# A change to a kernel

A Trainium2 kernel in raw Bass. Each change is traced through the code before it is run; then its result is given, and at the end why.

## The inputs

From the reference program:

~~~python
kernel_name = 'mk_decoder_postln_d2_seqx_r8_49f7e9'
~~~

The reference program's inputs, by name, type and shape:

~~~text
x: float32 [8, 56, 256]
ctx_2048: float32 [8, 1500, 256]
mask_BxS2_ik0: int32 [8, 1500]
L0_attn_Wq: float32 [256, 2048]
L0_attn_bq: float32 [2048]
L0_attn_Wk: float32 [256, 2048]
L0_attn_bk: float32 [2048]
L0_attn_Wv: float32 [256, 2048]
L0_attn_bv: float32 [2048]
L0_attn_Wo: float32 [2048, 256]
L0_attn_bo: float32 [256]
L0_xattn_Wq: float32 [256, 256]
L0_xattn_bq: float32 [256]
L0_xattn_Wkv: float32 [256, 512]
L0_xattn_bkv: float32 [512]
L0_xattn_Wp: float32 [256, 256]
L0_xattn_bp: float32 [256]
L0_ffn_w1: float32 [256, 256]
L0_ffn_w3: float32 [256, 256]
L0_ffn_w2: float32 [256, 256]
L0_ffn_wr: float32 [8, 256]
L1_attn_Wq: float32 [256, 256]
L1_attn_bq: float32 [256]
L1_attn_Wk: float32 [256, 256]
L1_attn_bk: float32 [256]
L1_attn_Wv: float32 [256, 256]
L1_attn_bv: float32 [256]
L1_attn_Wo: float32 [256, 256]
L1_attn_bo: float32 [256]
L1_xattn_Wq: float32 [256, 256]
L1_xattn_bq: float32 [256]
L1_xattn_Wk: float32 [256, 256]
L1_xattn_bk: float32 [256]
L1_xattn_Wv: float32 [256, 256]
L1_xattn_bv: float32 [256]
L1_xattn_Wo: float32 [256, 256]
L1_xattn_bo: float32 [256]
L1_xattn_ln_gamma: float32 [256]
L1_xattn_ln_beta: float32 [256]
L1_xattn_residual_scale: float32 []
L1_ffn_gate_weight: float32 [8, 256]
L1_ffn_gate_up_weights: float32 [8, 352, 256]
L1_ffn_down_weights: float32 [8, 256, 176]
L1_ffn_shared_gate_up: float32 [704, 256]
L1_ffn_shared_down: float32 [256, 352]
~~~

## The kernel

This version passes the check below. Parts that the changes do not touch are left out, as marked.

~~~python
import functools
from contextlib import ExitStack
import numpy as np
import concourse.bass as bass
from concourse import mybir
from concourse.alu_op_type import AluOpType as ALU
F32 = mybir.dt.float32
BF16 = mybir.dt.bfloat16
F16 = mybir.dt.float16
I16 = mybir.dt.int16
I32 = mybir.dt.int32
U32 = mybir.dt.uint32
ACT = mybir.ActivationFunctionType
AX = mybir.AxisListType
B, T, D, S = 8, 56, 256, 1500
TOKENS = B * T
# ... lines 17 to 19 left out
KEYS = B * S
KP = 125
KT = KEYS // KP
H = 16
HD = D // H
# ... lines 25 to 28 left out
E, F, FS = 8, 176, 352
UNIT = 2 * KP
V_STEP = 2
UNITS = KEYS // UNIT
PAIRS = H // 2
BLOCK = 500
BLOCKS = KEYS // BLOCK
# ... lines 36 to 38 left out
CUTS = 5
# ... lines 40 to 52 left out
class Core:
    def __init__(self, nc, ctx):
        self.nc, self.ctx = nc, ctx
# ... lines 56 to 68 left out
    def sems(self, prefix, names):
        return {n: self.sem(f"{prefix}_{n}") for n in names.split()}
def linker(engine, sem, before=0):
# ... lines 72 to 79 left out
def keep_busy(nc, k, bank, n):
    for _ in range(n):
# ... lines 82 to 86 left out
        last = nc.vector.bn_stats(k.stats[:, t, :], k.sum[:, t, :])
    link(last)
    for t in range(TT):
        last = nc.vector.bn_aggr(k.mv[:, t, :], k.stats[:, t, :])
# ... lines 91 to 94 left out
        last = nc.vector.tensor_scalar(k.x_tok[:, t, :], k.sum[:, t, :], k.mv[:, t, 0:1],
                                       k.rstd[:, t:t + 1], ALU.subtract, ALU.mult)
# ... lines 97 to 102 left out
def transpose_rows(nc, k, out, rows):
    for c in range(C2):
        for t in range(TT):
            last = nc.tensor.transpose(out[:, c, t * TP:(t + 1) * TP],
                                       rows[:, t, c * 128:(c + 1) * 128], k.ident[0:TP, 0:TP])
    return last
def norm_tensor(nc, pe, k, s, xT_psum, spare=None, fill=20):
    if spare is not None:
# ... lines 111 to 115 left out
def attention_tensor(nc, pe, k, s, score_operands, value_product, sc, pt, o, spare=None):
    for g in range(GROUPS + 3):
# ... lines 118 to 144 left out
        if spare is not None:
            keep_busy(nc, k, spare, 2)
def attention_vector(nc, dve, k, s, add_term, sc):
# ... lines 148 to 152 left out
    for g in range(GROUPS + 1):
# ... lines 154 to 162 left out
        if g >= 1:
# ... lines 164 to 168 left out
            nc.vector.tensor_tensor(k.prob[:, i % 2], k.expo[:, i % 2],
                                    bcast(k.row[:, i % 2, 8:12].unsqueeze(2), [TP, 4, TP]),
                                    ALU.mult).then_inc(s["p_ready"], 1)
def attention_scalar(nc, act, k, s, pt, o, place_output):
    for g in range(GROUPS + 3):
        if g < GROUPS:
# ... lines 175 to 177 left out
            for j in range(4):
                last = nc.scalar.activation(k.expo[:, g % 2, j], k.shift[:, g % 2, j], ACT.Exp,
# ... lines 180 to 193 left out
def attention_buffers(nc, ctx, k):
    buffer = lambda name: ctx.enter_context(nc.sbuf_tensor(f"{name}_{k.phase}", [TP, 2, 4, TP], F32))
    k.shift, k.expo, k.prob, k.probT = buffer("shift"), buffer("expo"), buffer("prob"), buffer("probT")
    k.row = ctx.enter_context(nc.sbuf_tensor(f"row_{k.phase}", [TP, 2, 12], F32))
def layer0_attention(nc, k, d):
    k.phase = "a0"
    with ExitStack() as ctx:
        sb = lambda n, sh, dt=F32: ctx.enter_context(nc.sbuf_tensor(n, sh, dt))
# ... lines 202 to 211 left out
        attention_buffers(nc, ctx, k)
# ... lines 213 to 215 left out
        ps = ctx.enter_context(nc.psum_tensor("a0_ps", [128, 8, 512], F32))
# ... lines 217 to 220 left out
        with nc.Block() as block:
            @block.sync
            def _(sp):
                sp.dma_start(k.x_T[:], d["x_T"].rearrange("(c p) n -> p c n", p=128)).then_inc(s["x"], 16)
                for i in range(4):
                    of = slice(i * 4 * DH0, (i + 1) * 4 * DH0)
                    for n, name in enumerate(("a0_Wq", "a0_Wk")):
                        sp.dma_start(w[:, n, :, of], d[name].rearrange("(c p) n -> p c n", p=128)[:, :, of])\
# ... lines 229 to 239 left out
            def _(pool):
# ... lines 241 to 271 left out
            def _(pe):
# ... lines 273 to 316 left out
            def _(act):
# ... lines 318 to 334 left out
            def _(dve):
# ... lines 336 to 356 left out
def load_keys(sp, k, pair, chunk):
    at = slice(chunk * CHUNK, (chunk + 1) * CHUNK)
    for side in range(2):
        h = 2 * pair + side
        for j, part in enumerate(K_PARTS):
            if part is not None:
                row = 64 * side + 16 * j
                sp.dma_start(k.kx[row:row + 16, pair % 2, at], k.k_parts[part, h * HD:(h + 1) * HD, at])\
                    .then_inc(k.kx_loaded[pair % 2][chunk], 16)
TIMES = (PAIRS + 1) * BLOCKS + LAG
SIDE_FROM, SIDE_EARLY, SIDE_LATE, SIDE_HALVES = 2, 42, 6, 7
# ... lines 368 to 378 stand in the diff
    late, early = T - PAIRS * BLOCKS, SIDE_HALVES * (T - SIDE_FROM)
    if 0 <= early < EARLY_PARTS:
        return list(range(early, min(early + SIDE_HALVES, EARLY_PARTS)))
    if 0 <= late < 4 * SIDE_LATE:
        return [EARLY_PARTS + late]
    return []
def folded_pair(T):
    pair, at = divmod(second(T) - BLOCKS - 2, BLOCKS)
    return pair if at == 0 and 0 <= pair < PAIRS - 1 else None
def steps(T):
# ... lines 389 to 395 stand in the diff
        if T < FIRST_PASS:
            for _ in range(SIDE_PLACES.get((what, i), 0)):
                if sides:
                    yield "side", sides.pop(0)
        elif (what, i) == LATE_SIDE_PLACE and sides:
            yield "side", sides.pop(0)
    if folded_pair(T) is not None:
        yield "fold", folded_pair(T)
def ring_places():
# ... lines 405 to 413 stand in the diff
    at["fold", PAIRS - 1] = n
    return at
def taken_counts(place):
    kind = {n: what[0] for what, n in place.items()}
    kind.update({n + 1: "pair" for what, n in place.items() if what[0] == "pair"})
    counts, done = [], {"taken": 0, "placed": 0}
    for n in range(place["fold", PAIRS - 1] + 1):
        by = "placed" if kind[n] in ("maxima", "fold") else "taken"
# ... lines 422 to 424 left out
def ring_banks(place):
    wide = min(n for what, n in place.items() if what[0] in ("pair", "one", "mixed") and what[1] >= FIRST_PASS)
    banks, before, last = [], [], {}
    for n in range(place["fold", PAIRS - 1] + 1):
        banks.append(n % 4 if n < wide else n % 3)
        before.append(last.get(banks[n]))
        last[banks[n]] = n
    return banks, before
def layer0_cross_attention(nc, k, d):
    with ExitStack() as ctx:
        sb = lambda n, sh, dt=F32: ctx.enter_context(nc.sbuf_tensor(n, sh, dt))
        SLOTS = 6
        IN_LOOP = 6
        ROUNDS = UNITS // IN_LOOP
        VALUES_AT, KEYS_AHEAD = 3, 6
        kx = k.kx
        kv_w, bias_rows = k.kv_w, k.kv_bias_rows
        ones = sb("c0_ones", [KP, KP], BF16)
        rows = sb("c0_rows", [128, 3, C2, UNIT])
# ... lines 444 to 469 left out
        q_mixed = k.x_T[:].rearrange("p c n -> p (c n)")[:, 0:PAIRS * 64].bitcast(F16)\
            .rearrange("p (a n) -> p a n", n=128)
        ones_row = sb("c0_onesrow", [16, BLOCK], F16)
        top = sb("c0_top", [128, 2, 7, BLOCKS])
        row = sb("c0_row", [128, 3, 7])
        row_parts = sb("c0_rowparts", [128, 2, 3, 8], F16)
        offset = sb("c0_offset", [KP, TOKENS], F16)
        total = sb("c0_total", [KP, 32])
        fold = sb("c0_fold", [128, 2 * (HD + 1)])
        late = lambda np_, at, n: values[0:np_, KT * D // 2 + at:KT * D // 2 + at + n]
        expo = late(KP, 0, 5376).rearrange("p (s a n) -> p s a n", s=SLOTS, a=2)
        probs = late(KP, 5376, 2688).bitcast(F16).rearrange("p (s a n) -> p s a n", s=SLOTS, a=2)
# ... lines 482 to 494 left out
        side_k = k_back_all[:, 0:K_SLOTS * C2 * UNIT].rearrange("p (s c n) -> p s c n", s=K_SLOTS, c=C2)
        side_v = halves_all[0:KP, 0:V_SLOTS * H * (HD + 1)]\
            .rearrange("p (s h e) -> p s h e", s=V_SLOTS, e=HD + 1)
        ps = ctx.enter_context(nc.psum_tensor("c0_ps", [128, 8, 512], F32))
        cs = k.sems("b0", "ones ones_row l0 l1 l2 kv k_max v_unit v_seen v_read k_scale k_inv k_int k_float k_back hi lo kT "
# ... lines 500 to 506 stand in the diff
        kd = k.k_parts
        turned = ps[:, 6:8, :].bitcast(F16).rearrange("p b (i c j n) -> p b i c j n", i=2, c=C2, j=2)
        q_ps = ps[0:TP, 6:8, :].rearrange("p b (t n) -> p (b t) n", n=D)
        q_turned = ps[:, 6:8, :].bitcast(F16)[:, :, 0:C2 * TOKENS].rearrange("p i (c n) -> p i c n", c=C2)
        side_loaded = s["side_l0"], s["side_l1"], s["side_l2"]
# ... lines 512 to 514 left out
        pv = ps[:, 3, 0:TOKENS]
        place = ring_places()
        taken = taken_counts(place)
        ring_bank, ring_before = ring_banks(place)
        ring = lambda n: ps[:, ring_bank[n], :]
        wide = HD + 1
        def rounds(engine, step, flush=lambda r: None, after={}):
# ... lines 522 to 530 left out
        def behind(work, r, u, lag):
            if u >= lag:
                work(r, u - lag)
            elif not (isinstance(r, int) and r == 0):
                work(r - 1, u - lag + IN_LOOP)
        def wait_unit(engine, sem, r, u, lag=0, per_unit=1):
# ... lines 537 to 539 left out
        with nc.Block() as block:
            @block.sync
            def _(sp):
                def load_unit(m):
                    before = m - ROW_SLOTS
                    if before >= SIDE_EARLY:
                        sp.wait_ge(s["given"], place["side", 4 * before + 3] + 1)
                    elif before >= 0:
                        sp.wait_ge(s["v_given"], 2 * before + 2)
                    sp.dma_start(rows[:, m % ROW_SLOTS], ctx_src[:, :, m * UNIT:(m + 1) * UNIT])\
                        .then_inc(side_loaded[m % ROW_SLOTS], 16)
                def max_rows_of_ones(slot, third):
                    blocks = BLOCKS // 3
                    at = slice(third * blocks * BLOCK, (third + 1) * blocks * BLOCK)
                    for side in range(2):
                        row = 64 * side + MAX_ROW
                        sp.dma_start(kx[row:row + 16, slot, at].rearrange("p (b n) -> p b n", n=BLOCK),
                                     bcast(ones_row[:].unsqueeze(1), [16, blocks, BLOCK])).then_inc(s["kx_ones"], 16)
                def load(r, u):
                    wait_unit(sp, cs["kv"], r, u, 3)
                    sp.dma_start(rows[:, u % 3], ctx_src[:, :, bass.ds(r * (IN_LOOP * UNIT) + u * UNIT, UNIT)])\
                        .then_inc(loaded[u % 3], 16)
                def store(r, u):
                    if u % 2 == 0:
                        return
                    wait_unit(sp, cs["placed"], r, u)
# ... lines 566 to 578 left out
                def load_queries():
                    sp.wait_ge(cs["q_stored"], 16)
                    for side in range(2):
                        for j, part in enumerate(Q_PARTS):
                            if part is not None:
# ... lines 584 to 621 left out
                for T in range(TIMES):
                    load_in_first_pass(T)
                    for part in side_halves(T):
# ... lines 625 to 629 left out
                        else:
                            sp.wait_ge(s["taken"], taken[place["side", part]][1])
# ... lines 632 to 642 left out
                    if T == 2 * BLOCKS:
                        load_projection()
                    if 0 <= second(T) < PAIRS * BLOCKS:
                        pair, at = divmod(second(T), BLOCKS)
                        if at % (BLOCKS // CHUNKS) == BLOCKS // CHUNKS - 1 and pair + 2 < PAIRS:
                            sp.wait_ge(s["scored2"], pair * KT + (at + 1) * TILES_PER_BLOCK)
                            load_keys(sp, k, pair + 2, at // (BLOCKS // CHUNKS))
# ... lines 650 to 654 left out
            def _(pool):
# ... lines 656 to 664 left out
                def low(r, u):
# ... lines 666 to 668 left out
                def step(r, u):
                    behind(scale_back, r, u, 1)
                    behind(low, r, u, 1)
                def flush(r):
                    behind(scale_back, r, 0, 1)
                    behind(low, r, 0, 1)
                rounds(pool, step, flush)
                for i in range(4):
                    pool.wait_ge(s["const"], i + 1)
                    of = slice((i % 2) * wide, (i % 2 + 1) * wide)
                    nc.gpsimd.affine_select(out=fold[:, of], in_=fold[:, of], compare_op=ALU.not_equal, fill=1.0,
# ... lines 680 to 686 left out
                link = linker(pool, s["vlink"])
# ... lines 688 to 696 left out
                    at = v_rows[:, i * V_STEP:(i + 1) * V_STEP, :]
                    nc.gpsimd.tensor_tensor(at, at, bcast(v_inv.unsqueeze(1), [KP, V_STEP, D]), ALU.mult)\
                        .then_inc(cs["v_times"], 1)
                    pool.wait_ge(cs["v_times"], i + 1)
                for group in range(KT // 16):
                    sum_values(group)
# ... lines 703 to 708 stand in the diff
            def _(pe):
                keep_busy(nc, k, ps[:, 7, :], 15)
                pe.wait_ge(cs["ones"], 1)
                def project(r, u):
                    pe.wait_ge(loaded[u % 3], r * 32 + (u // 3 + 1) * 16)
                    wait_unit(pe, cs["k_int"], r, u, 3)
                    wait_unit(pe, cs["v_read"], r, u, 3)
                    for kv in range(2):
                        of = slice(kv * D, (kv + 1) * D)
                        bank = ps[0:KP, 2 * (u % 3) + kv, :]
                        nc.tensor.matmul(bank.rearrange("p (j n) -> p j n", j=2), ones[:],
                                         bcast(bias_rows[:, of].unsqueeze(1), [KP, 2, D]),
                                         start=True, stop=False, skip_group_check=True)
                        for j in range(2):
                            for c in range(C2):
                                last = nc.tensor.matmul(bank[:, j * D:(j + 1) * D],
                                                        rows[:, u % 3, c, j * KP:(j + 1) * KP],
                                                        kv_w[:, c, of], start=False, stop=(c == C2 - 1),
                                                        skip_group_check=True)
                    last.then_inc(cs["kv"], 1)
                def turn(r, u):
                    wait_unit(pe, cs["lo"], r, u)
                    wait_unit(pe, cs["placed"], r, u, 2)
# ... lines 732 to 761 left out
                def ring_free(n):
                    if ring_before[n] is not None:
                        by, count = taken[ring_before[n]]
                        pe.wait_ge(s[by], count)
                def keys_loaded(T):
                    pair, at = divmod(T, BLOCKS)
                    if at % (BLOCKS // CHUNKS) == 0:
                        pe.wait_ge(k.kx_loaded[pair % 2][at // (BLOCKS // CHUNKS)],
                                   (pair // 2 + 1) * 16 * CHUNK_LOADS)
                def first(T, t, a, n):
                    pair, at = divmod(T, BLOCKS)
                    of, q0 = slice(64 * a, 64 * a + 64), 64 * a + t * 128
                    nc.tensor.matmul(ring(n)[:, 0:BLOCK], qx[of, pair, q0:q0 + 128],
                                     kx[of, pair % 2, at * BLOCK:(at + 1) * BLOCK],
                                     start=True, stop=True).then_inc(s["given"], 1)
                def both_heads(T, t):
                    n = place["pair", T, t]
                    own, other = ring_before[n], ring_before[n + 1]
                    if own is not None and (other is None or other < own or taken[own][0] != taken[other][0]):
                        ring_free(n)
# ... lines 782 to 798 stand in the diff
                    ring_free(n)
                    for t in range(3):
                        nc.tensor.matmul(ring(n)[MAX_ROW:MAX_ROW + 3, t * 128:(t + 1) * 128],
                                         row_parts[:, pair % 2, :, t], k.ident_h[:], start=True, stop=True)
                        nc.tensor.matmul(ring(n)[64 + MAX_ROW:64 + MAX_ROW + 3, 64 + t * 128:64 + (t + 1) * 128],
                                         row_parts[:, pair % 2, :, 4 + t], k.ident_h[:], start=True, stop=True)
                    nc.tensor.matmul(ring(n)[MAX_ROW:MAX_ROW + 3, 384:448], row_parts[:, pair % 2, :, 3],
                                     k.ident_h[:, 0:64], start=True, stop=True)
                    nc.tensor.matmul(ring(n)[64 + MAX_ROW:64 + MAX_ROW + 3, 0:64], row_parts[:, pair % 2, :, 3],
                                     k.ident_h[:, 64:128], start=True, stop=True).then_inc(s["given"], 1)
                def side(part):
# ... lines 810 to 815 left out
                    if part < EARLY_PARTS:
                        bank, done = ps[:, 4 + 2 * kind + half, :], s["v_given" if kind else "k_given"]
                        if m == 0 and kind == 1:
                            pe.wait_ge(cs["placed"], UNITS)
                        if m > 0:
                            pe.wait_ge(s["v_taken" if kind else "k_taken"], 2 * (m - 1) + half + 1)
                    else:
                        n = place["side", part]
                        bank, done = ring(n), s["given"]
                        ring_free(n)
                    for c in range(C2):
                        if kind == 0:
                            last = nc.tensor.matmul(bank[:, 0:UNIT],
                                                    side_w[:, 0, c, half * 128:(half + 1) * 128],
                                                    rows[:, a, c, :], start=(c == 0), stop=(c == C2 - 1))
                        else:
                            last = nc.tensor.matmul(bank[0:KP, 0:D],
                                                    rows[:, a, c, half * KP:(half + 1) * KP],
                                                    side_w[:, 1, c, :], start=(c == 0), stop=(c == C2 - 1))
                    last.then_inc(done, 1)
                def score(n):
                    pair, tile = divmod(n, KT)
                    if tile == 0:
                        pe.wait_ge(s["placed"], taken[place["maxima", pair]][1])
                    if n >= 2:
                        pe.wait_ge(s["exp"], n - 1)
                    keys = slice(tile * KP, (tile + 1) * KP)
                    for a in range(2):
                        of = slice(64 * a, 64 * a + 64)
                        last = nc.tensor.matmul(ps[0:KP, 4 + 2 * (n % 2) + a, 0:TOKENS], kx[of, pair % 2, keys],
                                                qx[of, pair, :], start=True, stop=True)
                    last.then_inc(s["scored2"], 1)
                def total_product(b):
                    pair, at = divmod(b, KT // 2)
                    pe.wait_ge(s["exp"], 2 * b + 2)
                    if at == 0 and pair > 0:
# ... lines 852 to 860 stand in the diff
                    for g in range(4):
                        n, h = 2 * b + g // 2, 2 * pair + g % 2
                        last = nc.tensor.matmul(ps[32 * g:32 * g + HD, 3, 0:TOKENS],
                                                v_steps[:, n % KT, h * HD:(h + 1) * HD],
                                                probs[:, n % SLOTS, g % 2, :], start=False, stop=True,
                                                skip_group_check=True)
                    if at % 8 == 7:
                        if b == 7:
                            pe.wait_ge(s["vlink"], 7 * (KT // 16))
                        for g in range(4):
                            h = 2 * pair + g % 2
                            last = nc.tensor.matmul(ps[32 * g:32 * g + HD, 3, 0:TOKENS],
                                                    v_sums[:, at // 8, g // 2, h * HD:(h + 1) * HD], offset[:],
                                                    start=False, stop=True, skip_group_check=True)
                    last.then_inc(s["pv"], 1)
                def fold_groups(pair):
                    n = place["fold", pair]
                    pe.wait_ge(s["pv_sb"], pair + 1)
                    ring_free(n)
                    for t in range(TT):
                        last = nc.tensor.matmul(ring(n)[0:TP, t * 2 * wide:(t + 1) * 2 * wide],
                                                groups_out[:, pair % 2, t * TP:(t + 1) * TP], fold[:],
                                                start=True, stop=True)
                    last.then_inc(s["given"], 1)
# ... lines 885 to 890 left out
                pe.wait_ge(s["q_mixed"], 2)
                for T in range(TIMES):
                    if T < PAIRS * BLOCKS:
                        keys_loaded(T)
                    if T == BLOCKS + LAG:
                        pe.wait_ge(s["k_taken"], 2 * SIDE_EARLY)
                        pe.wait_ge(s["v_taken"], 2 * SIDE_EARLY)
                    n = second(T) * TILES_PER_BLOCK
# ... lines 899 to 908 stand in the diff
                            side(i)
                        elif what == "score":
                            score(n + i)
                        elif what == "total" and n // 2 + i >= PRODUCT_LAG:
                            total_product(n // 2 + i - PRODUCT_LAG)
                        elif what == "value" and n // 2 + i >= PRODUCT_LAG:
                            value_product(n // 2 + i - PRODUCT_LAG)
                        elif what == "fold":
# ... lines 917 to 924 left out
                pe.wait_ge(s["ctx"], 1)
                transpose_rows(nc, k, ps[:, 0:2, 0:TOKENS], ctx_rows).then_inc(s["ctxT"], 1)
                pe.wait_ge(s["ctxT_sb"], 1)
# ... lines 928 to 935 left out
            def _(dve):
                nc.vector.memset(ones[:], 0.0).then_inc(cs["vlink"], 1)
                dve.wait_ge(cs["vlink"], 1)
# ... lines 939 to 943 left out
                nc.vector.memset(total[:], 0.0).then_inc(s["qx_zero"], 1)
                dve.wait_ge(cs["vzero"], 1)
                def highest_value(r, u):
                    first = r * (2 * IN_LOOP) + 2 * u
                    wait_unit(dve, cs["v_read"], r, u)
                    wait_unit(dve, cs["v_seen"], r, u, 1)
                    nc.vector.tensor_reduce(v_unit[:], v_rows[:, bass.ds(first, 2), :].rearrange(
# ... lines 951 to 995 left out
                def clear_mixed():
                    nc.vector.memset(q_mixed.bitcast(F32), 0.0).then_inc(s["qx_zero"], 1)
                def mix_queries():
                    dve.wait_ge(s["qx_zero"], 4)
                    dve.wait_ge(s["qx"], 16 * 6)
                    nc.vector.tensor_copy(q_mixed[0:64, :, 0:64], qx[0:64, :, 384:448]).then_inc(s["q_mixed"], 1)
                    nc.vector.tensor_copy(q_mixed[64:128, :, 64:128], qx[64:128, :, 0:64]).then_inc(s["q_mixed"], 1)
                rounds(dve, quantise, flush, {(0, 0): query, (1, 0): clear_mixed, (1, 5): mix_queries})
                nc.vector.memset(total[:, HD:HD + 1], 1.0).then_inc(s["side_ones"], 1)
                nc.vector.memset(offset[:], -ROUND_AT).then_inc(s["side_ones"], 1)
                def highest(n, pair, tile, at):
                    dve.wait_ge(s["given"], n + 1)
                    nc.vector.tensor_reduce(top[:, pair % 2, tile, at:at + 1], ring(n)[:, 0:BLOCK], AX.X, ALU.max)\
                        .then_inc(s["taken"], 1)
                def last_maximum(pair):
                    T = (pair + 1) * BLOCKS - 1
                    return max(place["mixed", T, 0], place["one", T, 0], place["one", T, 1], place["pair", T, 2] + 1)
                def cut_maxima(pair, step):
                    parts = row_parts[:, pair % 2, :, 0:7]
                    if step > 0:
                        dve.wait_ge(s["link"], (CUTS - 1) * pair + CUT_AFTER[step])
                    if step == 0:
                        last = nc.vector.tensor_reduce(row[:, 1, :], top[:, pair % 2], AX.X, ALU.max)
                    elif step == 1:
                        last = nc.vector.tensor_scalar(parts[:, 0, :], row[:, 1, :], -UNSCALE, None, ALU.mult)
                    elif step < 4:
                        last = nc.vector.scalar_tensor_tensor(row[:, 0, :] if step == 2 else parts[:, 1, :],
                                                              row[:, 1, :], -UNSCALE, parts[:, 0, :],
                                                              ALU.mult, ALU.subtract)
                    else:
                        last = nc.vector.tensor_tensor(parts[:, 2, :], row[:, 0, :], parts[:, 1, :], ALU.subtract)
                    last.then_inc(s["rows"] if step == CUTS - 1 else s["link"], 1)
# ... lines 1028 to 1039 left out
                def take_side(part):
# ... lines 1041 to 1048 left out
                    else:
                        n = place["side", part]
                        dve.wait_ge(s["given"], n + 1)
                        bank, done = ring(n), s["taken"]
# ... lines 1053 to 1066 left out
                for T in range(TIMES):
                    pair, at = divmod(T, BLOCKS)
                    cut = 0
                    if T == VALUES_AT:
                        value_scale()
                    for what, i in steps(T):
# ... lines 1073 to 1090 stand in the diff
                            cut_maxima(PAIRS - 1, step)
                dve.wait_ge(s["placed"], taken[place["fold", PAIRS - 1]][1])
                link = linker(dve, s["tail"])
                dve.wait_ge(s["w"], 32)
                link(nc.vector.tensor_tensor(k.res[:], k.x_tok[:], bcast(bias.unsqueeze(1), [TP, TT, D]),
                                             ALU.add))
# ... lines 1097 to 1100 left out
                nc.vector.tensor_tensor(
                    ctx_rows.rearrange("p t (g n) -> p g t n", g=PAIRS),
                    scaled.rearrange("p g t a e -> p g t (a e)"),
                    bcast(k.v_scale[0:TP, :].rearrange("p (g n) -> p g n", g=PAIRS).unsqueeze(2),
                          [TP, PAIRS, TT, 2 * HD]), ALU.mult).then_inc(s["ctx"], 1)
# ... lines 1106 to 1108 left out
            def _(act):
# ... lines 1110 to 1119 left out
                def high(r, u):
# ... lines 1121 to 1123 left out
                def place_keys(r, u):
                    slot, at = (u // 2) % 3, slice((u % 2) * UNIT, (u % 2 + 1) * UNIT)
# ... lines 1126 to 1128 left out
                    nc.scalar.activation(
                        parts[:, slot, :, :, at].rearrange("p i c (j n) -> p (i c) j n", j=2),
                        turned[:, u % 2, :, :, :, 0:KP].rearrange("p i c j n -> p (i c) j n"),
                        ACT.Copy).then_inc(cs["placed"], 1)
                def step(r, u):
# ... lines 1134 to 1138 left out
                    behind(high, r, u, 1)
                def flush(r):
                    for u in range(3):
# ... lines 1142 to 1144 left out
                        if u == 0:
                            behind(high, r, u, 1)
# ... lines 1147 to 1170 left out
                def place_maxima(pair):
                    n = place["maxima", pair]
                    act.wait_ge(s["given"], n + 1)
                    for a in range(2):
                        at = slice(64 * a + MAX_ROW, 64 * a + MAX_ROW + 3)
                        last = nc.scalar.activation(qx[at, pair, :], ring(n)[at, 0:TOKENS], ACT.Copy)
                    last.then_inc(s["placed"], 1)
                def take_fold(pair):
                    n = place["fold", pair]
                    act.wait_ge(s["given"], n + 1)
                    nc.scalar.activation(out[:, pair].rearrange("p t a e -> p (t a e)"),
                                         ring(n)[0:TP, 0:TT * 2 * wide], ACT.Copy).then_inc(s["placed"], 1)
                def take_groups(pair):
                    act.wait_ge(s["pv"], (pair + 1) * (KT // 2))
                    if pair >= 2:
                        act.wait_ge(s["placed"], taken[place["fold", pair - 2]][1])
                    nc.scalar.activation(groups_out[:, pair % 2, :], pv, ACT.Copy).then_inc(s["pv_sb"], 1)
                def exponentials(n):
                    act.wait_ge(s["scored2"], n + 1)
# ... lines 1190 to 1196 stand in the diff
                    for what, i in steps(T):
                        if what == "side" and i < EARLY_PARTS and i // 2 % 2 == 0:
                            j = 2 * (i // 4) + i % 2
                            if 0 <= j - KEYS_AHEAD < KT // V_STEP:
                                value_steps(j - KEYS_AHEAD)
                            take_side_keys(j)
                        elif what == "maxima":
                            place_maxima(i)
                        elif what == "score":
# ... lines 1206 to 1209 left out
                        elif what == "fold":
# ... lines 1211 to 1213 left out
                act.wait_ge(s["ctxT"], 1)
                nc.scalar.activation(ctx_T, ps[:, 0:2, 0:TOKENS], ACT.Copy).then_inc(s["ctxT_sb"], 1)
# ... lines 1216 to 1227 left out
        last = nc.vector.max(r[:, t, 16:24], r[:, t, 0:8])
    link(last)
    for t in range(TT):
        last = nc.vector.max_index(k.route_at[:, t, :], r[:, t, 16:24], r[:, t, 0:8])
# ... lines 1232 to 1244 left out
def layer0_mlp(nc, k, d):
    with ExitStack() as ctx:
        sb = lambda n, sh, dt=F32: ctx.enter_context(nc.sbuf_tensor(n, sh, dt))
# ... lines 1248 to 1252 left out
        mixed = sb("f0_mixed", [128, C2, E])
        y_sb = sb("f0_y", [TP, TT, D])
        ps = ctx.enter_context(nc.psum_tensor("f0_ps", [128, 8, 512], F32))
        s = k.sems("f0", "wr w1 w3 w2 layer1 logits shifted exp gates h1 h1_sb h2 h2_sb mixed mixed_sb y link zero iota " + NORM_SEMS)
        logits = ps[0:TP, 0, 0:TT * E].rearrange("p (t e) -> p t e", e=E)
        h2_ps = ps[0:TP, 3:5, :].rearrange("p b (t n) -> p (b t) n", n=D)
        with nc.Block() as block:
            @block.sync
            def _(sp):
# ... lines 1262 to 1267 left out
            def _(pool):
# ... lines 1269 to 1273 left out
            def _(pe):
# ... lines 1275 to 1302 left out
                last.then_inc(s["mixed"], 1)
                pe.wait_ge(s["mixed_sb"], 1)
                pe.wait_ge(s["w2"], 16)
                for c in range(C2):
                    last = nc.tensor.matmul(ps[0:E, 6, 0:D], mixed[:, c, :], w[:, 2, c, :],
# ... lines 1308 to 1311 left out
            def _(act):
                act.wait_ge(s["shifted"], 1)
                nc.scalar.activation(k.route[:, :, 8:16], k.route[:, :, 0:8], ACT.Exp).then_inc(s["exp"], 1)
# ... lines 1315 to 1320 left out
            def _(dve):
# ... lines 1322 to 1327 left out
                dve.wait_ge(s["exp"], 1)
                route_choose(nc, link, k, gates[:], True, s["gates"])
                dve.wait_ge(s["mixed"], 1)
                nc.vector.tensor_copy(mixed[:], ps[:, 5, 0:C2 * E].rearrange("p (c e) -> p c e", e=E))\
# ... lines 1332 to 1335 left out
def layer1_attention(nc, k, d):
    k.phase = "a1"
    with ExitStack() as ctx:
        sb = lambda n, sh, dt=F32: ctx.enter_context(nc.sbuf_tensor(n, sh, dt))
# ... lines 1340 to 1346 left out
        place = sb("a1_place", [TP, TP])
        o_rows = sb("a1_o", [TP, TT, D])
        o_T = sb("a1_oT", [128, C2, TOKENS])
        attention_buffers(nc, ctx, k)
        ps = ctx.enter_context(nc.psum_tensor("a1_ps", [128, 8, 512], F32))
# ... lines 1352 to 1357 left out
        with nc.Block() as block:
            @block.sync
            def _(sp):
# ... lines 1361 to 1365 left out
            def _(pool):
# ... lines 1367 to 1372 left out
                nc.gpsimd.tensor_copy(place[:], place_i[:]).then_inc(s["mask"], 1)
# ... lines 1374 to 1378 left out
                for h in range(H):
                    nc.gpsimd.tensor_scalar(term[:, h, :], place[:], float(-(T - 1)), float(np.float32(slopes[h])),
# ... lines 1381 to 1390 left out
            def _(pe):
# ... lines 1392 to 1425 left out
            def _(act):
# ... lines 1427 to 1442 left out
            def _(dve):
# ... lines 1444 to 1468 left out
        last = nc.scalar.activation(q_heads[:, 1, h, :], q_T[:, 1, :], ACT.Copy, scale=k.head_mask[:, h:h + 1])
    return last
def layer1_cross_attention(nc, k, d):
    with ExitStack() as ctx:
        sb = lambda n, sh, dt=F32: ctx.enter_context(nc.sbuf_tensor(n, sh, dt))
# ... lines 1474 to 1484 left out
        sums = sb("c1_sums", [T, 4, H])
# ... lines 1486 to 1488 left out
        ps = ctx.enter_context(nc.psum_tensor("c1_ps", [128, 8, 512], F32))
# ... lines 1490 to 1501 left out
        with nc.Block() as block:
            @block.sync
            def _(sp):
                for n in range(4, 2 * B):
                    sp.wait_ge(s["pv"], (n - 3) * HALF_TILES)
# ... lines 1507 to 1509 left out
            def _(pe):
# ... lines 1511 to 1518 left out
                def score(n, group, c):
                    b, i = divmod(n, TILES)
                    half, at = divmod(i, HALF_TILES)
                    of, heads = slice(32 * group, 32 * group + 32), slice(2 * group, 2 * group + 2)
# ... lines 1523 to 1543 left out
                def product(n):
                    b, i = divmod(n, TILES)
                    pe.wait_ge(s["exp"], n + 1)
# ... lines 1547 to 1555 left out
                    last.then_inc(s["pv"], 1)
# ... lines 1557 to 1564 left out
                def merge(b):
                    pe.wait_ge(s["rows"], b + 1)
# ... lines 1567 to 1593 left out
            def _(act):
# ... lines 1595 to 1601 left out
                def keep(b):
                    act.wait_ge(s["pv"], b * TILES + TILES)
# ... lines 1604 to 1611 left out
                for n in range(KT):
# ... lines 1613 to 1615 left out
                    nc.scalar.activation(probs[:, n % PROBS], clipped[:, n % CLIPPED], ACT.Exp)\
                        .then_inc(s["exp"], 1)
# ... lines 1618 to 1627 left out
            def _(dve):
# ... lines 1629 to 1640 left out
                def normalise(b):
# ... lines 1642 to 1647 left out
                    total = turned[:, :, HD]
# ... lines 1649 to 1655 left out
                    nc.vector.tensor_tensor(
                        out[:].rearrange("p (h e) -> p h e", e=HD), turned[:, :, 0:HD],
                        bcast(sums[:, 1, :].unsqueeze(2), [T, H, HD]), ALU.mult).then_inc(s["rows"], 1)
# ... lines 1659 to 1694 left out
EC = E * F // 128
# ... lines 1696 to 1726 left out
    tiles = slice(half * HALF_TILES, (half + 1) * HALF_TILES)
# ... lines 1728 to 1745 left out
        at = (n - EC) * 128
        sp.dma_start(wd[0:size(n), n, :], d["f1_Sd"][at:at + size(n), :]).then_inc(loaded, 16)
EXPERT_LOADS = 6 + SC
def layer1_experts(nc, k, d):
    with ExitStack() as ctx:
# ... lines 1751 to 1758 left out
        ps = ctx.enter_context(nc.psum_tensor("f1_ps", [128, 8, 512], F32))
        s = k.sems("f1", "logits shifted exp gates gT gT_sb sel select up silu mid inner down link "
# ... lines 1761 to 1763 left out
        with nc.Block() as block:
            @block.sync
            def _(sp):
# ... lines 1767 to 1770 left out
            def _(pool):
# ... lines 1772 to 1779 left out
            def _(pe):
# ... lines 1781 to 1786 left out
                def up(n):
# ... lines 1788 to 1791 left out
                    of = sgu if n >= EC else wgu
# ... lines 1793 to 1810 left out
                def down(n):
                    pe.wait_ge(s["inner"], n + 1)
                    for t in range(TT):
                        last = nc.tensor.matmul(y[:, t, :], inner[0:size(n), n % 2, t * TP:(t + 1) * TP],
                                                wd[0:size(n), n, :], start=(n == 0 and t % 2 == 0), stop=True,
                                                skip_group_check=True)
# ... lines 1817 to 1823 left out
            def _(act):
                act.wait_ge(s["shifted"], 1)
                nc.scalar.activation(k.route[:, :, 8:16], k.route[:, :, 0:8], ACT.Exp).then_inc(s["exp"], 1)
# ... lines 1827 to 1837 left out
            def _(dve):
# ... lines 1839 to 1842 left out
                dve.wait_ge(s["exp"], 1)
# ... lines 1844 to 1860 left out
def program(nc, k, d, phases=99):
    ctx = k.ctx
# ... lines 1863 to 1891 left out
    with ExitStack() as cross, ExitStack() as own:
        for n, sublayer in enumerate(sublayers[:phases]):
# ... lines 1894 to 1900 left out
            if n == 1:
                k.v_scale = cross.enter_context(nc.sbuf_tensor("v_scale", [KP, D], F32))
                k.kx = cross.enter_context(nc.sbuf_tensor("kx", [128, 2, KEYS], F16))
# ... lines 1904 to 1956 left out
~~~

## The check

Each version is built for the chip and then run in the instruction-level simulator with its race detector on. The run must end, and the outputs must be finite and agree with the reference within bounds. A version can fail by a data race, a semaphore race, a deadlock, NaN or inf, wrong values, a read of memory that it has not written, or a refusal by the build. The simulator fills memory that was never written with NaN and refuses most reads of bytes that still belong to an earlier tile.

## Change 1, to the kernel above

~~~diff
--- before.py
+++ after.py
@@ -368,11 +368,12 @@
 EARLY_PARTS = 4 * SIDE_EARLY
 K_SLOTS, V_SLOTS, ROW_SLOTS = 3, 5, 3
 FIRST_PASS = BLOCKS + LAG
-SIDE_PLACES = {("pair", 2): 4, ("one", 1): 3}
+SIDE_PLACES = {("low", 0): 4, ("pair", 2): 3}
 LATE_SIDE_PLACE = "pair", 0
-FIRST_ORDER = (("pair", 0), ("pair", 2), ("one", 0), ("mixed", 0), ("one", 1))
-ORDER = (("one", 0), ("one", 1), ("total", 0), ("mixed", 0), ("score", 0), ("score", 1), ("pair", 0), ("total", 1),
-         ("pair", 2), ("score", 2), ("value", 0), ("value", 1), ("score", 3))
+FIRST_ORDER = (("pair", 0), ("low", 0), ("high", 0), ("pair", 2))
+ORDER = (("pair", 0), ("total", 0), ("low", 0), ("score", 0), ("score", 1), ("pair", 2), ("total", 1), ("high", 0),
+         ("score", 2), ("value", 0), ("value", 1), ("score", 3))
+FILLS = "pair", "low", "high"
 def second(T):
     return T - (BLOCKS + LAG)
 def side_halves(T):
@@ -389,7 +390,7 @@
     scoring, again = T < PAIRS * BLOCKS, 0 <= second(T) < PAIRS * BLOCKS
     sides = side_halves(T)
     for what, i in FIRST_ORDER if T < FIRST_PASS else ORDER:
-        if what in ("pair", "one", "mixed") and scoring or what in ("score", "total", "value") and again:
+        if what in FILLS and scoring or what in ("score", "total", "value") and again:
             yield what, i
         if (what, i) == ("pair", 0) and T % BLOCKS == 1 and 0 < T // BLOCKS <= PAIRS:
             yield "maxima", T // BLOCKS - 1
@@ -405,9 +406,15 @@
     at, n = {}, 0
     for T in range(TIMES):
         for what, i in steps(T):
-            if what in ("pair", "one", "mixed"):
+            if what == "pair":
                 at[what, T, i] = n
-                n += 2 if what == "pair" else 1
+                n += 2
+            elif what == "low":
+                at["one", T, 1], at["mixed", T, 0] = n, n + 1
+                n += 2
+            elif what == "high":
+                at["one", T, 0] = n
+                n += 1
             elif what in ("maxima", "fold") or what == "side" and i >= EARLY_PARTS:
                 at[what, i] = n
                 n += 1
@@ -500,7 +507,7 @@
                    "placed stored vlink vzero v_reduced v_scale v_inv v_times v_int v_steps "
                    "q_load q q_link q_halves q_turned q_out q_stored")
         s = k.sems("c0", "side_w side_l0 side_l1 side_l2 k_given k_taken k_st0 k_st1 k_st2 v_given v_taken v_st0 v_st1 v_st2 v_st3 v_st4 side_ones qx qx_zero q_mixed kx_ones w const "
-                   "given taken placed rows link scored2 exp rounded vlink pv pv_sb tail ctx ctxT ctxT_sb y "
+                   "given taken placed low totals rows link scored2 exp rounded vlink pv pv_sb tail ctx ctxT ctxT_sb y "
                    + NORM_SEMS)
         loaded = [cs["l0"], cs["l1"], cs["l2"]]
         ctx_src = d["ctx_T"].rearrange("(c p) n -> p c n", p=128)
@@ -703,6 +710,8 @@
                 k.clear_sems(pool)
                 for n in range(PAIRS * KT):
                     pool.wait_ge(s["exp"], n + 1)
+                    if n >= SLOTS:
+                        pool.wait_ge(s["pv"], (n - SLOTS) // 2 + 1)
                     nc.gpsimd.tensor_scalar(probs[:, n % SLOTS], expo[:, n % SLOTS], ROUND_AT, 1.0,
                                             ALU.add, ALU.mult).then_inc(s["rounded"], 1)
             @block.tensor
@@ -782,17 +791,26 @@
                     ring_free(n + 1)
                     first(T, t, 0, n)
                     first(T, t, 1, n + 1)
-                def one_head(T, a):
-                    n = place["one", T, a]
+                def half_mixed(T, a):
+                    pair, at = divmod(T, BLOCKS)
+                    of = slice(64 * a, 64 * a + 64)
+                    return nc.tensor.matmul(ring(place["mixed", T, 0])[:, 0:BLOCK], q_mixed[of, pair, :],
+                                            kx[of, pair % 2, at * BLOCK:(at + 1) * BLOCK],
+                                            start=(a == 0), stop=(a == 1), skip_group_check=True)
+                def low_mixed(T):
+                    n = place["one", T, 1]
+                    own, other = ring_before[n], ring_before[n + 1]
+                    if own is not None and (other is None or other < own or taken[own][0] != taken[other][0]):
+                        ring_free(n)
+                    ring_free(n + 1)
+                    half_mixed(T, 0).then_inc(s["low"], 1)
+                    first(T, 1, 1, n)
+                def high_mixed(T):
+                    n = place["one", T, 0]
                     ring_free(n)
-                    first(T, 1, a, n)
-                def mixed(T):
-                    pair, at = divmod(T, BLOCKS)
-                    n = place["mixed", T, 0]
-                    ring_free(n)
-                    nc.tensor.matmul(ring(n)[:, 0:BLOCK], q_mixed[:, pair, :],
-                                     kx[:, pair % 2, at * BLOCK:(at + 1) * BLOCK],
-                                     start=True, stop=True).then_inc(s["given"], 1)
+                    pe.wait_ge(s["low"], T + 1)
+                    half_mixed(T, 1).then_inc(s["given"], 1)
+                    first(T, 1, 0, n)
                 def maxima(pair):
                     n = place["maxima", pair]
                     pe.wait_ge(s["rows"], pair + 1)
@@ -852,9 +870,10 @@
                         pe.wait_ge(s["pv_sb"], pair)
                     for g in range(4):
                         n = 2 * b + g // 2
-                        nc.tensor.matmul(ps[32 * g:32 * g + 32, 3, 0:TOKENS], total[:],
-                                         expo[:, n % SLOTS, g % 2, :], start=(at == 0), stop=False,
-                                         skip_group_check=True)
+                        last = nc.tensor.matmul(ps[32 * g:32 * g + 32, 3, 0:TOKENS], total[:],
+                                                expo[:, n % SLOTS, g % 2, :], start=(at == 0), stop=False,
+                                                skip_group_check=True)
+                    last.then_inc(s["totals"], 1)
                 def value_product(b):
                     pair, at = divmod(b, KT // 2)
                     pe.wait_ge(s["rounded"], 2 * b + 2)
@@ -899,10 +918,10 @@
                     for what, i in steps(T):
                         if what == "pair":
                             both_heads(T, i)
-                        elif what == "one":
-                            one_head(T, i)
-                        elif what == "mixed":
-                            mixed(T)
+                        elif what == "low":
+                            low_mixed(T)
+                        elif what == "high":
+                            high_mixed(T)
                         elif what == "maxima":
                             maxima(i)
                         elif what == "side":
@@ -1073,18 +1092,20 @@
                         if what == "pair":
                             highest(place["pair", T, i], pair, i, at)
                             highest(place["pair", T, i] + 1, pair, 4 + i, at)
-                        elif what == "one":
-                            highest(place["one", T, i], pair, 1 + 4 * i, at)
-                        elif what == "mixed":
+                        elif what == "low":
+                            highest(place["one", T, 1], pair, 5, at)
+                        elif what == "high":
                             highest(place["mixed", T, 0], pair, 3, at)
+                            highest(place["one", T, 0], pair, 1, at)
                         elif what == "side":
                             take_side(i)
-                        if at == 0 and T > 0 and what in ("pair", "one", "mixed"):
+                        if at == 0 and T > 0 and what in FILLS:
                             if cut == 0:
                                 dve.wait_ge(s["taken"], taken[last_maximum(pair - 1)][1])
-                            if cut < CUTS:
-                                cut_maxima(pair - 1, cut)
-                                cut += 1
+                            for _ in range(1 if what == "low" else 2):
+                                if cut < CUTS:
+                                    cut_maxima(pair - 1, cut)
+                                    cut += 1
                     if T == PAIRS * BLOCKS:
                         dve.wait_ge(s["taken"], taken[last_maximum(PAIRS - 1)][1])
                         for step in range(CUTS):
@@ -1190,7 +1211,8 @@
                     if n == 0:
                         act.wait_ge(cs["v_steps"], KT // V_STEP)
                     if n >= SLOTS:
-                        act.wait_ge(s["pv"], (n - SLOTS) // 2 + 1)
+                        act.wait_ge(s["rounded"], n - SLOTS + 1)
+                        act.wait_ge(s["totals"], (n - SLOTS) // 2 + 1)
                     nc.scalar.activation(expo[:, n % SLOTS], ps[0:KP, 4 + 2 * (n % 2):6 + 2 * (n % 2), 0:TOKENS],
                                          ACT.Exp, scale=UNSCALE, bias=LN255).then_inc(s["exp"], 1)
                 for T in range(TIMES):
~~~

### Trace

1. Hunks in order.
- Orders and places: `SIDE_PLACES`, `FIRST_ORDER`, `ORDER`, `FILLS`. `one`/`mixed` steps become `low` and `high`.
- `steps`: filter on `FILLS`.
- `ring_places`: `low` takes numbers for `("one", T, 1)` and `("mixed", T, 0)`; `high` takes one for `("one", T, 0)`.
- Semaphores `low` and `totals` are added.
- Pool: `tensor_scalar` into `probs` gains a wait on `pv`.
- PE: `half_mixed`, `low_mixed` and `high_mixed` replace `one_head` and `mixed`; the mixed product is split into two K=64 halves in one ring bank.
- PE: `total_product` increments `totals`.
- PE dispatch follows the new names.
- DVE: `low` reads one1; `high` reads mixed, then one0; cuts are spread 1 or 2 per step.
- ACT: the `expo` slot wait changes from `pv` to `rounded` and `totals`.

2. Slot reuse of `expo` and `probs`. For n=6, ACT waits `rounded >= 1` and `totals >= 1`. Slot 0 of `expo` is read by Pool instruction 0 (its increment gives `rounded` 1) and by `total_product(0)`, whose last matmul increments `totals`. PE matmuls complete in program order, so an increment on the fourth covers all four. For n=7 the waits are 2 and 1, and `total_product(0)` covers tiles 0 and 1. Pool n=6 waits `pv >= 1`, the product that reads `probs` slots 0 and 1. A cycle through `totals` would need `total_product(b)` to wait on an exponential that itself waits for it; directly it waits only for `exp >= 2b+2` and, at a pair's start, `pv_sb`. This part closes on `pool.wait_ge(s["pv"], (n - SLOTS) // 2 + 1)`.

3. First-pass ring. Here `FIRST_ORDER` is pair 0, low, high, pair 2, and `banks.append(n % 4 ...)` applies. Let m be the number of pair 0 at some T, with no maxima between. Then pair 0 = m, m+1; one1 = m+2; mixed = m+3; one0 = m+4; pair 2 = m+5, m+6. Increments of `given`: m+1, m+2, then one1 gives m+3 (the low half goes to `low` instead), then the high half gives m+4, one0 m+5, pair 2 m+6 and m+7. DVE reads one1 at m+3, mixed at m+4, one0 at m+5. Count order and number order agree. A maxima after pair 0 shifts everything after it equally. Early sides use `k_given`/`v_given`, so they take no ring number.

4. The split product. Do halves on row tiles 0 and 64 meet in one bank? The PSUM page of the Trainium skill says two different row tiles may not write one bank × quadrant at once and that software must order them. `pe.wait_ge(s["low"], T + 1)` orders half 1 after half 0; `low` rises once per T, so the count is right at T=0 (1) and T=191 (192). Flags are `start=(a == 0)`, so the second half accumulates on set bits if nothing else starts in that bank in between. In the first pass, one1 (m+2) and one0 (m+4) have banks differing from m+3 modulo 4. The neighbouring `first` calls run in the other row tile on other banks. The first pass holds.

5. Second-pass numbers. `ORDER` begins pair 0, total 0, low, score 0, score 1, pair 2, total 1, high. Pair 2 now stands between low and high. Numbers: pair 0 = m, m+1; one1 = m+2; mixed = m+3; pair 2 = m+4, m+5; one0 = m+6. Maxima come only after pair 0 and folds at the end of the step list, so nothing else lies between low and high. Late sides need `T - PAIRS * BLOCKS >= 0`, when no scoring remains. From `wide` on, banks are n % 3. So one0 has bank (m+6) % 3 = m % 3 and mixed has (m+3) % 3 = m % 3: the same bank. `ring_before[m+6]` is m+3.

6. Does `ring_free(m+6)` therefore hang, since mixed cannot be read before high finishes it? Let c be `taken` before pair 0. In number order, entry m+3 is the fourth taken, c+4 (the body lines of `taken_counts` are left out, but counts are built over n in order). DVE's actual order is pair 0 a (c+1), pair 0 b (c+2), one1 (c+3), pair 2 a (c+4), pair 2 b, mixed, one0. Pair 2 a is number m+4 and waits `given >= m+5`. PE supplies m+1, m+2, then one1 m+3, then pair 2 m+4 and m+5. So DVE reads pair 2 a and `taken` reaches c+4. PE's wait passes without mixed having been read. There is no hang here.

7. PE then runs in `high_mixed`: `half_mixed(T, 1).then_inc(s["given"], 1)`, raising `given` to m+6, and directly after it `first(T, 1, 0, n)` with `start=True` into `ring(m+6)`, the bank just completed. DVE's pair 2 b (number m+5) waits `given >= m+6`, which the half product supplies. Next `highest(place["mixed", T, 0], ...)` waits only `given >= m+4`, already met. Its `tensor_reduce` reads that bank while PE's one0 matmul writes it. No wait puts one0 behind this read: the only candidate is `ring_free`, shown in step 6 to be satisfied by pair 2 a.

8. Is there a second conflict in the same place? `half_mixed(T, 1)` uses partitions 64:128 and `first(T, 1, 0, n)` uses 0:64, different row tiles, into the same bank and partitions with no wait between. The PSUM page says this raises a collision or gives wrong sums. Even without overlap, one0 overwrites the mixed sum, so its maxima could be lost.

9. Range of T. `FIRST_PASS = BLOCKS + LAG`, with BLOCKS = 12000 / 500 = 24. Scoring lasts until PAIRS*BLOCKS = 192. `LAG` is left out, but any moderate value leaves many such T, and each meets the conflict.

10. Remaining places. Cuts: at `at == 0`, pair 0 gives 2, low 1, the next fill 2, which makes CUTS = 5; `last_maximum` takes the maximum over all places, and by then all of that T's reads have raised `taken`. For the next T, pair 0 at m+7, m+8 waits for entry m+5's count, c+6, by which DVE has read both pair 2 banks. No earlier stop appears.

11. Weighing. The slot semaphores and the first pass hold. In the second pass, mixed and one0 share a ring bank with an unordered read and overwrite on every schedule. The race detector should meet this before the output comparison; wrong values are the second possibility and a hang a distant third. The forecast is a data race on the mixed bank at the first T of the second pass.

Verdict before the run: it fails with a data race (chance of passing: 4 in 100).

### Result

The version failed with a data race.

~~~text
PsumBankConflict: PSUM bank conflict (core 0): PE WRITE(c0_ps) and the earlier PE WRITE(c0_ps) both use PSUM bank 0, partitions 0-31, and nothing orders them: the earlier instruction is PE instruction #1846 and engine PE is only synchronized with PE instructions through #1845. PSUM collision: two Tensor Engine matmuls from different row tiles (stationary operands at SBUF partitions 64 and 0, tiling mode 64x128) write the same PSUM bank quadrant (partitions 0-127 and 0-127) without ordering. The PE array runs different row tiles of one tiling mode concurrently; on trn2 this is NRT error 1004 (PSUM_COLLISION) at 4 or more fp32 columns per matmul and silently wrong sums at 1-2 columns.
Prior Instruction I-5991 :  PE Matmult wait:S[c0_low]>=27 out=[dt.float32@c0_ps_set:[[4096, 128], [1, 500]]] in=[dt.float16@kx_set+1549000:[[24000, 64], [1, 500]], dt.float16@x_T_set+114816:[[1792, 64], [1, 128]]] start_tensor_calc=False stop_tensor_calc=True tile_size=(64, 128) tile_position=(64, 0)  update:S[c0_given]++1
Current Instruction I-5992 :  PE Matmult out=[dt.float32@c0_ps_set:[[4096, 128], [1, 500]]] in=[dt.float16@kx_set+13000:[[24000, 64], [1, 500]], dt.float16@c0_qx_set+576:[[3584, 64], [1, 128]]] start_tensor_calc=True stop_tensor_calc=True tile_size=(64, 128) tile_position=(0, 0)  update:S[c0_given]++1
~~~

## Trying a fix

Step 8 found it: at T=26 (`c0_low>=27`) the prior I-5991, row tile 64, closes mixed; the current I-5992, row tile 0, starts one0 in the same bank 0. With `("pair", 2)` after `("high", 0)` in `ORDER`, one0 becomes m+4, another bank modulo 3, as `FIRST_ORDER` already arranges.

~~~diff
--- before.py
+++ after.py
@@ -372,5 +372,5 @@
 LATE_SIDE_PLACE = "pair", 0
 FIRST_ORDER = (("pair", 0), ("low", 0), ("high", 0), ("pair", 2))
-ORDER = (("pair", 0), ("total", 0), ("low", 0), ("score", 0), ("score", 1), ("pair", 2), ("total", 1), ("high", 0),
+ORDER = (("pair", 0), ("total", 0), ("low", 0), ("score", 0), ("score", 1), ("high", 0), ("total", 1), ("pair", 2),
          ("score", 2), ("value", 0), ("value", 1), ("score", 3))
 FILLS = "pair", "low", "high"
~~~

Mixed is m+3, one0 m+4 and pair 2 m+5, m+6. One0 waits for m+1's read; pair 2 waits for mixed's read, whose sum `high_mixed` has already given. DVE then reads in number order, so each `taken` count names its own bank. A maxima shifts the later entries alike, and the cuts still reach five. The remaining risk is a later fault around `totals`, the folds or the left-out lines, none of it visible here. Chance of passing: 86 in 100.

The patched version passed the check.

The run confirms the cause: with high before pair 2 in `ORDER`, the kernel passes; the patched version was not run on a chip. The patch cures the fault by giving one0 another bank and adds no wait. It gives up the places of pair 2 and `total` 1 between the two halves of the mixed product; scores 0 and 1 still stand there. No other printed place shows the same slip.

## Why change 1 failed

The rule is on the PSUM page of the Trainium skill: different row tiles may not write one bank × quadrant at once, and software must order them. It measures error 1004 on trn2 at 4 or more fp32 columns; these write 500, so a run on the chip could end with that error. Before the change, one full-height matmul made the mixed product, and banks were read in number order.

The trace in hindsight. The forecast was right. Step 5's equal banks modulo 3 and step 6's passed wait decided it, and step 8 names the pair that the message reports. Step 11 ranks the DVE read of mixed against one0's write first; that conflict also stands in the code but was not the one reported, and the patched version removes it, since its numbers follow the read order. Step 9 rested on the left-out `LAG`, and step 6 on `taken_counts`, whose body is partly left out. The conflict at T = 26 closes step 9's doubt, and the issue of one0 bears out step 6's passed wait.

To carry over. When a change reorders steps over a rotating set of PSUM banks, recompute each step's bank, and check that the count guarding reuse follows the consumer's real reading order. When a matmul is split into row tiles, check that its neighbour in the other row tile writes another bank or other quadrants, or is ordered by a wait.
